# A change to a kernel

A Trainium2 kernel in Tile. Each change is traced through the code before it is run; then its result is given, and at the end why.

## The kernel

This version passes the check below.

~~~python
from contextlib import ExitStack
import heapq
import concourse.bass as bass
import concourse.tile as tile
from concourse import mybir
from concourse.masks import make_identity
from concourse._compat import with_exitstack
F32 = mybir.dt.float32
BF16 = mybir.dt.bfloat16
I32 = mybir.dt.int32
AF = mybir.ActivationFunctionType
ALU = mybir.AluOpType
AX = mybir.AxisListType
PSUM = bass.MemoryType.PSUM
P = 128
FAR = -(2.0**100)
LOWEST = -3.0e38
EPS = 1e-5
PE, DVE, ACT, POOL, SP = range(5)
LAG = {PE: 230, DVE: 140, ACT: 150, POOL: 100, SP: 4000}
SLOTS = {"b8": (8, 3), "b4": (11, 4), "b2": (12, 4), "b1": (10, 2), "ps": (8, 2), "tiny": (1000, 0)}
DEPTH = 3
PERIOD = 110000
class Later:
    def __init__(self, kind, name, shape, dtype=F32):
        self.kind, self.name, self.shape, self.dtype = kind, name, shape, dtype
        self.real = None
        self.log = []
        self.left = 0
        self.owner = None
    def __getitem__(self, index):
        index = index if isinstance(index, tuple) else (index,)
        box = []
        for k, n in enumerate(self.shape):
            i = index[k] if k < len(index) else slice(None)
            box.append((i, i + 1) if isinstance(i, int) else i.indices(n)[:2])
        return Ref(self, index, tuple(box))
    @property
    def all(self):
        return self[()]
class Ref:
    def __init__(self, of, index, box, views=()):
        self.of, self.index, self.box, self.views = of, index, box, views
    def view(self, f):
        return Ref(self.of, self.index, self.box, self.views + (f,))
    def ap(self):
        a = self.of.real[self.index] if self.index else self.of.real
        for f in self.views:
            a = f(a)
        return a
class Piece:
    __slots__ = ("engine", "ns", "run", "after", "then", "waits", "ready", "tiles", "key", "graph", "start", "tail", "args")
class Plan:
    def __init__(self):
        self.graphs = []
    def begin(self):
        self.pieces = []
        self.graphs.append(self.pieces)
    def add(self, engine, ns, outs, ins, run, holds=()):
        p = Piece()
        p.engine, p.ns, p.run, p.graph = engine, ns, run, len(self.graphs) - 1
        p.then, p.tiles, p.waits, p.ready, p.tail = [], [], 0, 0, 0
        p.args = [*outs, *ins]
        p.after = {}
        for refs, writes in ((ins, False), (outs, True)):
            for r in refs:
                if not isinstance(r, Ref):
                    continue
                t = r.of
                if t.kind == "":
                    continue
                if t.owner is None:
                    t.owner = p
                elif t.owner is not p:
                    p.after[id(t.owner)] = t.owner
                for box, q, wrote in t.log:
                    if (writes or wrote) and q is not p and all(a < d and c < b for (a, b), (c, d) in zip(box, r.box)):
                        p.after[id(q)] = q
                if writes:
                    t.log = [
                        e for e in t.log if not all(c <= a and b <= d for (a, b), (c, d) in zip(e[0], r.box))
                    ]
                t.log.append((r.box, p, writes))
                if t not in p.tiles:
                    p.tiles.append(t)
                    t.left += 1
        for t in holds:
            t.owner = p
            t.left += 1
            p.tiles.append(t)
        for q in p.after.values():
            q.then.append(p)
        self.pieces.append(p)
    def order(self):
        for b, pieces in enumerate(self.graphs):
            for p in reversed(pieces):
                p.tail = p.ns + max(
                    (q.tail + (LAG[p.engine] if q.engine != p.engine else 0) for q in p.then), default=0
                )
            for n, p in enumerate(pieces):
                p.waits = len(p.after)
                p.key = (b * PERIOD - p.tail, b, n)
        free = {k: n for k, (n, _) in SLOTS.items()}
        held = [dict.fromkeys(SLOTS, 0) for _ in self.graphs]
        undone = [len(g) for g in self.graphs]
        ready = [[] for _ in LAG]
        idle = [True] * len(LAG)
        events, n, oldest, admitted, done = [], 0, 0, 0, []
        def admit():
            nonlocal admitted
            while admitted < len(self.graphs) and admitted < oldest + DEPTH:
                for p in self.graphs[admitted]:
                    if p.waits == 0:
                        heapq.heappush(ready[p.engine], (p.key, p))
                admitted += 1
        def may(p):
            need = {}
            for t in p.tiles:
                if t.owner is p:
                    need[t.kind] = need.get(t.kind, 0) + 1
            for k, c in need.items():
                rest = free[k] - c
                if rest < 0:
                    return None
                if p.graph != oldest and rest < SLOTS[k][1] - held[oldest][k]:
                    return None
            return need
        admit()
        now = 0
        while True:
            for e in range(len(LAG)):
                if not idle[e]:
                    continue
                back = []
                while ready[e]:
                    key, p = heapq.heappop(ready[e])
                    need = may(p)
                    if need is None:
                        back.append((key, p))
                        continue
                    for k, c in need.items():
                        free[k] -= c
                        held[p.graph][k] += c
                    p.start = now
                    done.append(p)
                    idle[e] = False
                    n += 1
                    heapq.heappush(events, (now + p.ns, 0, n, e, None))
                    heapq.heappush(events, (now + p.ns + LAG[e], 1, n, e, p))
                    for q in p.then:
                        if q.engine == e:
                            n += 1
                            heapq.heappush(events, (now + p.ns, 2, n, e, q))
                    break
                for x in back:
                    heapq.heappush(ready[e], x)
            if not events:
                break
            now = events[0][0]
            while events and events[0][0] == now:
                _, kind, _, e, p = heapq.heappop(events)
                if kind == 0:
                    idle[e] = True
                    continue
                arrived = [p] if kind == 2 else [q for q in p.then if q.engine != e]
                for q in arrived:
                    q.waits -= 1
                    if q.waits == 0 and q.graph < admitted:
                        heapq.heappush(ready[q.engine], (q.key, q))
                if kind == 1:
                    for t in p.tiles:
                        t.left -= 1
                        if t.left == 0:
                            free[t.kind] += 1
                            held[p.graph][t.kind] -= 1
                    undone[p.graph] -= 1
                    while oldest < len(self.graphs) and undone[oldest] == 0:
                        oldest += 1
                        admit()
        if oldest < len(self.graphs):
            left = [p for p in self.graphs[oldest] if p not in done]
            raise RuntimeError(f"the plan is stuck: {free} {held[oldest]} {[[(t.name, t.kind) for t in p.tiles] + [p.waits] for p in left[:6]]}")
        self.end = now
        return done
@with_exitstack
def gat_stack(
    ctx: ExitStack,
    tc: tile.TileContext,
    x: bass.AP,
    adj: bass.AP,
    w0: bass.AP,
    a0: bass.AP,
    mlp1_w: bass.AP,
    mlp1_b: bass.AP,
    mlp2_w: bass.AP,
    mlp2_b: bass.AP,
    w_fc: bass.AP,
    a_fc: bass.AP,
    w_hand: bass.AP,
    a_hand: bass.AP,
    w2: bass.AP,
    a2: bass.AP,
    w3: bass.AP,
    a3: bass.AP,
    out: bass.AP,
):
    nc = tc.nc
    B, N, D = x.shape
    NT = N // P
    KD = D // P
    H = a0.shape[0]
    HD = D // H
    F = mlp1_w.shape[1]
    KF = F // P
    HF = F // 2
    const = ctx.enter_context(tc.tile_pool(name="const", bufs=1))
    sb = ctx.enter_context(tc.tile_pool(name="sb", bufs=1))
    small = ctx.enter_context(tc.tile_pool(name="small", bufs=8))
    ps = ctx.enter_context(tc.tile_pool(name="ps", bufs=SLOTS["ps"][0], space=PSUM))
    def sized(kind, name, shape, dtype=F32):
        return sb.tile(shape, dtype, name=name, tag=kind, bufs=SLOTS[kind][0])
    def take(t):
        if t.kind == "ps":
            t.real = ps.tile(t.shape, t.dtype, name=t.name, tag="ps")
        elif t.kind == "tiny":
            t.real = small.tile(t.shape, t.dtype, name=t.name)
        else:
            t.real = sized(t.kind, t.name, t.shape, t.dtype)
    ident = const.tile([P, P], F32, name="ident")
    make_identity(nc, ident)
    ones = const.tile([P, 2], F32, name="ones")
    nc.gpsimd.memset(ones, 1.0)
    minus1 = const.tile([P, 1], F32, name="minus1")
    nc.gpsimd.memset(minus1, -1.0)
    neg_half = const.tile([P, NT], F32, name="neg_half")
    nc.gpsimd.memset(neg_half, -0.5)
    def load_w(w, name, extra=0):
        k = w.shape[0] // P
        n = w.shape[1]
        t = const.tile([P, k, n + extra], F32, name=name)
        nc.sync.dma_start(out=t[:, :, :n], in_=w.rearrange("(k p) n -> p k n", p=P))
        return t
    def fold(dst, wt, n_heads, hd, a_row, which):
        for k in range(wt.shape[1]):
            prod = sized("b2", "prod", [P, n_heads, hd])
            nc.vector.tensor_tensor(
                prod,
                wt[:, k, : n_heads * hd].rearrange("p (h d) -> p h d", h=n_heads),
                a_row[:, :, which, :],
                ALU.mult,
            )
            nc.vector.tensor_reduce(dst[:, k, :], prod, AX.X, ALU.add)
    def bcast_row(a, n_heads, hd, name):
        t = sized("b4", "a_row_" + name, [P, n_heads, 2, hd])
        nc.scalar.dma_start(
            out=t.rearrange("p h s d -> p (h s d)"),
            in_=a.rearrange("x y -> (x y)").rearrange("(o n) -> o n", o=1).to_broadcast([P, n_heads * 2 * hd]),
        )
        return t
    w0x = load_w(w0, "w0x", 2 * H)
    ar = bcast_row(a0, H, HD, "0")
    fold(w0x[:, :, D : D + H], w0x, H, HD, ar, 0)
    fold(w0x[:, :, D + H : D + 2 * H], w0x, H, HD, ar, 1)
    adj_sb = sized("b8", "adj_sb", [P, NT, N], I32)
    nc.sync.dma_start(out=adj_sb, in_=adj.rearrange("(t p) j -> p t j", p=P))
    def transposed(m, name):
        mT = const.tile([P, NT, N], BF16, name="farT_" + name)
        for jt in range(NT):
            tr = ps.tile([P, N], F32, name="tr", tag="ps")
            for it in range(NT):
                nc.tensor.transpose(
                    tr[:, it * P : (it + 1) * P], m[:, it, jt * P : (jt + 1) * P], ident
                )
            nc.vector.tensor_copy(mT[:, jt, :], tr)
        return mT
    def masks(op, name):
        m = sized("b8", "m_" + name, [P, NT, N])
        nc.vector.tensor_scalar(m, adj_sb, 0.0, FAR, op, ALU.mult)
        some = const.tile([P, NT], F32, name="some_" + name)
        nc.vector.tensor_reduce(some, m, AX.X, ALU.max)
        lift = const.tile([P, NT], F32, name="lift_" + name)
        nc.vector.tensor_scalar(lift, some, -1.0, None, ALU.mult)
        nc.vector.tensor_scalar(some, some, 0.0, None, ALU.is_equal)
        mT = transposed(m, name)
        near = sized("b8", "near_" + name, [P, NT, N])
        far = const.tile([P, NT, N], BF16, name="far_" + name)
        for t in range(NT):
            nc.vector.tensor_scalar(near[:, t, :], m[:, t, :], some[:, t : t + 1], None, ALU.mult)
        nc.vector.tensor_copy(far, near)
        return m, mT, near, far, some, lift
    _, farT_nz, near, far_nz, some, lift_nz = masks(ALU.is_equal, "nz")
    farT_some = transposed(near, "some")
    m_pos, farT_pos, _, far_pos, _, lift_pos = masks(ALU.is_le, "pos")
    m_self = sized("b8", "m_self", [P, NT, N])
    nc.gpsimd.affine_select(
        out=m_self,
        in_=m_pos,
        pattern=[[P, NT], [-1, N]],
        compare_op=ALU.not_equal,
        fill=0.0,
        base=0,
        channel_multiplier=1,
    )
    farT_self = transposed(m_self, "self")
    w1 = load_w(mlp1_w, "w1")
    b1 = const.tile([P, KF], F32, name="b1")
    nc.scalar.dma_start(out=b1, in_=mlp1_b.rearrange("(k p) -> p k", p=P))
    wfc = const.tile([P, KF, 2, HF + 1], F32, name="wfc")
    for g in range(2):
        nc.sync.dma_start(
            out=wfc[:, :, g, :HF], in_=w_fc[:, g * HF : (g + 1) * HF].rearrange("(k p) n -> p k n", p=P)
        )
    ar = bcast_row(a_fc, 1, F, "fc")
    for s in range(2):
        for k in range(KF):
            prod = sized("b2", "prod", [P, 2, HF])
            nc.vector.tensor_tensor(
                prod,
                wfc[:, k, :, :HF],
                ar[:, 0, s, :].rearrange("p (g d) -> p g d", g=2),
                ALU.mult,
            )
            nc.vector.tensor_reduce(
                wfc[:, k, s, HF : HF + 1], prod.rearrange("p g d -> p (g d)"), AX.X, ALU.add
            )
    wm2 = load_w(mlp2_w, "wm2")
    b2 = const.tile([P, KD], F32, name="b2")
    nc.scalar.dma_start(out=b2, in_=mlp2_b.rearrange("(k p) -> p k", p=P))
    def load_gat(w, a, name):
        t = load_w(w, name, 2)
        ar = bcast_row(a, 1, D, name)
        fold(t[:, :, D : D + 1], t, 1, D, ar, 0)
        fold(t[:, :, D + 1 : D + 2], t, 1, D, ar, 1)
        return t
    whx = load_gat(w_hand, a_hand, "whx")
    w2x = load_gat(w2, a2, "w2x")
    w3x = load_gat(w3, a3, "w3x")
    plan = Plan()
    do = plan.add
    def dve(n):
        return 70 + 1.04 * n
    def act(n, pointers=0):
        return 45 + 0.9 * n + 80 * pointers
    def mm_ns(n):
        return 2 * max(110, 4 + 0.83 * n)
    def copy(engine, dst, src, n):
        if engine == ACT:
            do(ACT, act(n), [dst], [src], nc.scalar.copy)
        else:
            do(DVE, dve(n), [dst], [src], nc.vector.tensor_copy)
    def transposes(dst, srcs, holds=()):
        def run(o, *parts):
            return [nc.tensor.transpose(o[:, n * P : (n + 1) * P], a, ident) for n, a in enumerate(parts)]
        do(PE, 110 * len(srcs), [dst], srcs, run, holds)
    def product(dst, lhs, rhs, n, holds=()):
        nk = len(lhs)
        def run(o, *parts):
            return [
                nc.tensor.matmul(o, lhsT=parts[k], rhs=parts[nk + k], start=(k == 0), stop=(k == nk - 1))
                for k in range(nk)
            ]
        do(PE, nk * mm_ns(n), [dst], lhs + rhs, run, holds)
    def whole(t):
        r = Later("", "", t.shape)
        r.real = t
        return r
    W0, W1, WFC, WM2, WH, W2, W3 = (whole(t) for t in (w0x, w1, wfc, wm2, whx, w2x, w3x))
    def layernorm_relu_T(xt):
        stats = Later("tiny", "stats", [P, NT, 6])
        mv = Later("tiny", "mv", [P, NT, 2])
        rstd = Later("tiny", "rstd", [P, NT])
        shift = Later("tiny", "shift", [P, NT])
        h = Later("b4", "h", [P, NT, D])
        hT = Later("b4", "hT", [P, KD, N])
        for t in range(NT):
            do(DVE, 312, [stats[:, t, :]], [xt[:, t, :]], nc.vector.bn_stats)
        for t in range(NT):
            do(DVE, 90, [mv[:, t, :]], [stats[:, t, :]], nc.vector.bn_aggr)
        do(POOL, 200, [rstd.all], [mv[:, :, 1]], lambda o, a: nc.gpsimd.tensor_scalar(o, a, EPS, None, ALU.add))
        do(POOL, 1020, [rstd.all], [rstd.all], lambda o, a: nc.gpsimd.tensor_tensor(o, a, neg_half, ALU.pow))
        do(
            DVE,
            95,
            [shift.all],
            [mv[:, :, 0], rstd.all],
            lambda o, a, b: nc.vector.scalar_tensor_tensor(o, a, -1.0, b, ALU.mult, ALU.mult),
        )
        for t in range(NT):
            do(
                ACT,
                493,
                [h[:, t, :]],
                [xt[:, t, :], shift[:, t : t + 1], rstd[:, t : t + 1]],
                lambda o, a, m, s: nc.scalar.activation(o, a, AF.Relu, bias=m, scale=s),
            )
        for k in range(KD):
            tr = Later("ps", "tr", [P, N])
            transposes(tr.all, [h[:, t, k * P : (k + 1) * P] for t in range(NT)], () if k else [hT])
            copy(ACT if k % 2 == 0 else DVE, hT[:, k, :], tr.all, N)
        return hT
    def spread(cols, holds=()):
        row = Later("ps", "row", [P, N])
        transposes(row.all, [cols(t).view(lambda a: a.to_broadcast([P, P])) for t in range(NT)], holds)
        return row
    def peaks(t_col, far, peak):
        row = spread(t_col)
        for it in range(NT):
            left = Later("b1", "left", [P, N], BF16)
            def run(o, junk, a, it=it):
                return nc.vector.tensor_tensor_reduce(
                    out=junk,
                    in0=a,
                    in1=far[:, it, :],
                    scale=1.0,
                    scalar=LOWEST,
                    op0=ALU.add,
                    op1=ALU.max,
                    accum_out=o,
                )
            do(DVE, 700, [peak(it), left.all], [row.all], run)
    def score_columns(s, t, peak, lift, slope, shape):
        u, top, ca, cb, cc, ct = (Later("tiny", n, [P, *shape]) for n in ("u", "top", "ca", "cb", "cc", "ct"))
        stt = nc.vector.scalar_tensor_tensor
        do(DVE, 95, [u.all], [s, peak], lambda o, a, b: nc.vector.tensor_tensor(o, a, b, ALU.add))
        do(DVE, 95, [top.all], [u.all], lambda o, a: stt(o, a, slope, a, ALU.mult, ALU.max))
        if lift is not None:
            do(DVE, 95, [top.all], [top.all], lambda o, a: nc.vector.tensor_tensor(o, a, lift, ALU.subtract))
        do(DVE, 95, [ca.all], [s, top.all], lambda o, a, b: nc.vector.tensor_tensor(o, a, b, ALU.subtract))
        do(DVE, 95, [cb.all], [s, top.all], lambda o, a, b: stt(o, a, slope, b, ALU.mult, ALU.subtract))
        do(POOL, 200, [cc.all], [t], lambda o, a: nc.gpsimd.tensor_scalar(o, a, 1.0 - slope, None, ALU.mult))
        do(POOL, 200, [ct.all], [t], lambda o, a: nc.gpsimd.tensor_scalar(o, a, slope, None, ALU.mult))
        return ca, cb, cc, ct
    def weights_T(ca, cb, cc, ct, farT, even):
        rb = Later("b2", "rb", [P, N])
        pt = Later("b8", "pt", [P, NT, N])
        row_b = spread(cb, [rb, pt])
        copy(ACT, rb.all, row_b.all, N)
        row_a = spread(ca)
        for jt in range(NT):
            y = Later("b2", "y", [P, N])
            do(
                DVE,
                655,
                [y.all],
                [row_a.all, cc(jt), rb.all],
                lambda o, a, c, b: nc.vector.scalar_tensor_tensor(o, a, c, b, ALU.add, ALU.max),
            )
            if even:
                g = Later("b2", "g", [P, N])
                def mask(o, g, c, y, jt=jt):
                    return [
                        nc.gpsimd.tensor_scalar(g, farT[:, jt, :], 1.0, c, ALU.mult, ALU.add),
                        nc.gpsimd.tensor_tensor(o, y, g, ALU.add),
                    ]
                do(POOL, 1880, [y.all, g.all], [ct(jt), y.all], mask)
                do(ACT, 536, [pt[:, jt, :]], [y.all], lambda o, a: nc.scalar.activation(o, a, AF.Exp))
            else:
                def mask(o, y, jt=jt):
                    return nc.gpsimd.tensor_tensor(o, y, farT[:, jt, :], ALU.add)
                do(POOL, 1224, [y.all], [y.all], mask)
                do(
                    ACT,
                    624,
                    [pt[:, jt, :]],
                    [y.all, ct(jt)],
                    lambda o, a, c: nc.scalar.activation(o, a, AF.Exp, bias=c),
                )
        return pt
    def project(srcT, wx, n, holds=()):
        nk = srcT.shape[1]
        for t in range(NT):
            mm = Later("ps", "mm", [P, n])
            product(
                mm.all,
                [srcT[:, k, t * P : (t + 1) * P] for k in range(nk)],
                [wx(k) for k in range(nk)],
                n,
                holds if t == 0 else (),
            )
            yield t, mm
    def gat(srcT, wx, far, farT, lift, slope, own, finish):
        v = Later("b4", "v", [P, NT, D + 3])
        do(POOL, 80, [v[:, :, 0:1]], [srcT.all], lambda o, _: nc.gpsimd.memset(o, 1.0))
        for t, mm in project(srcT, lambda k: wx[:, k, : D + 2], D + 2):
            copy(ACT if t % 2 == 0 else DVE, v[:, t, 1 : D + 3], mm.all, D + 2)
        peak = Later("tiny", "peak", [P, NT])
        peaks(lambda t: v[:, t, D + 2 : D + 3], far, lambda it: peak[:, it : it + 1])
        if own:
            do(DVE, 95, [peak.all], [peak.all], lambda o, a: nc.vector.tensor_tensor(o, a, lift, ALU.subtract))
            do(
                DVE,
                95,
                [peak.all],
                [peak.all, v[:, :, D + 2]],
                lambda o, a, b: nc.vector.tensor_tensor(o, a, b, ALU.max),
            )
        cols = score_columns(v[:, :, D + 1], v[:, :, D + 2], peak.all, None if own else lift, slope, [NT])
        pt = weights_T(*(lambda t, c=c: c[:, t : t + 1] for c in cols), farT, not own)
        for it in range(NT):
            mm = Later("ps", "mm", [P, D + 1])
            product(
                mm.all,
                [pt[:, jt, it * P : (it + 1) * P] for jt in range(NT)],
                [v[:, jt, : D + 1] for jt in range(NT)],
                D + 1,
            )
            rden = Later("tiny", "rden", [P, 1])
            do(DVE, 90, [rden.all], [mm[:, 0:1]], nc.vector.reciprocal)
            finish(it, mm[:, 1 : D + 1], rden.all)
    def gat_heads(srcT, wx, far, farT, slope, finish):
        v = Later("b4", "vh", [P, NT, H, HD + 1])
        st = Later("tiny", "st", [P, 2, H, NT])
        do(POOL, 80, [v[:, :, :, 0:1]], [srcT.all], lambda o, _: nc.gpsimd.memset(o, 1.0))
        for t, mm in project(srcT, lambda k: wx[:, k, : D + 2 * H], D + 2 * H):
            copy(ACT, v[:, t, :, 1 : HD + 1], mm[:, :D].view(lambda a: a.rearrange("p (h d) -> p h d", h=H)), D)
            do(
                DVE,
                95,
                [st[:, :, :, t]],
                [mm[:, D : D + 2 * H].view(lambda a: a.rearrange("p (s h) -> p s h", s=2))],
                nc.vector.tensor_copy,
            )
        z = Later("b4", "zh", [P, NT, H, HD])
        peak = Later("tiny", "peak_h", [P, H, NT])
        for hd in range(H):
            peaks(lambda t: st[:, 1, hd, t : t + 1], far, lambda it: peak[:, hd, it : it + 1])
        cols = score_columns(st[:, 0], st[:, 1], peak.all, None, slope, [H, NT])
        for hd in range(H):
            pt = weights_T(*(lambda t, c=c: c[:, hd, t : t + 1] for c in cols), farT, False)
            mm = Later("ps", "mmh", [P, NT, HD + 1])
            for it in range(NT):
                product(
                    mm[:, it, :],
                    [pt[:, jt, it * P : (it + 1) * P] for jt in range(NT)],
                    [v[:, jt, hd, :] for jt in range(NT)],
                    HD + 1,
                    () if hd or it else [z],
                )
            rden = Later("tiny", "rdenh", [P, NT, 1])
            do(DVE, 100, [rden.all], [mm[:, :, 0:1]], nc.vector.reciprocal)
            do(
                DVE,
                95,
                [rden[:, :, 0]],
                [rden[:, :, 0]],
                lambda o, a: nc.vector.tensor_tensor(o, a, some, ALU.mult),
            )
            do(
                DVE,
                335,
                [z[:, :, hd, :]],
                [mm[:, :, 1 : HD + 1], rden.all],
                lambda o, a, r: nc.vector.tensor_tensor(o, a, r.to_broadcast([P, NT, HD]), ALU.mult),
            )
        for it in range(NT):
            finish(it, z[:, it].view(lambda a: a.rearrange("p h d -> p (h d)")), 1.0)
    def full_gat_T(srcT):
        stt = nc.vector.scalar_tensor_tensor
        hfc = Later("b8", "hfc", [P, NT, 2, HF + 1])
        for g in range(2):
            for t, mm in project(srcT, lambda k: WFC[:, k, g, :], HF + 1, () if g else [hfc]):
                copy(ACT if t % 2 == 0 else DVE, hfc[:, t, g, :], mm.all, HF + 1)
        s, t = hfc[:, :, 0, HF], hfc[:, :, 1, HF]
        row = spread(lambda t: hfc[:, t, 1, HF : HF + 1])
        tmax = Later("tiny", "tmax", [P, 1])
        do(DVE, dve(N), [tmax.all], [row.all], lambda o, a: nc.vector.tensor_reduce(o, a, AX.X, ALU.max))
        c = Later("tiny", "c", [P, 4, NT])
        u = Later("tiny", "uf", [P, NT])
        top = Later("tiny", "topf", [P, NT])
        do(DVE, 95, [u.all], [s, tmax.all], lambda o, a, m: nc.vector.tensor_scalar(o, a, m, None, ALU.add))
        do(DVE, 95, [top.all], [u.all], lambda o, a: stt(o, a, 0.2, a, ALU.mult, ALU.max))
        do(DVE, 95, [c[:, 0, :]], [u.all, top.all], lambda o, a, b: nc.vector.tensor_tensor(o, a, b, ALU.subtract))
        do(DVE, 95, [c[:, 1, :]], [u.all, top.all], lambda o, a, b: stt(o, a, 0.2, b, ALU.mult, ALU.subtract))
        do(DVE, 95, [c[:, 2, :]], [t, tmax.all], lambda o, a, m: nc.vector.tensor_scalar(o, a, m, None, ALU.subtract))
        do(DVE, 95, [c[:, 3, :]], [c[:, 2, :]], lambda o, a: nc.vector.tensor_scalar(o, a, 0.2, None, ALU.mult))
        do(ACT, 120, [c.all], [c.all], lambda o, a: nc.scalar.activation(o, a, AF.Exp))
        pt = Later("b8", "ptf", [P, NT, N])
        r_row = spread(lambda t: c[:, 0, t : t + 1], [pt])
        q_row = spread(lambda t: c[:, 1, t : t + 1])
        for jt in range(NT):
            ra = Later("b2", "ra", [P, N])
            do(
                ACT,
                570,
                [ra.all],
                [r_row.all, c[:, 2, jt : jt + 1]],
                lambda o, a, k: nc.scalar.activation(o, a, AF.Copy, scale=k),
            )
            do(
                DVE,
                665,
                [pt[:, jt, :]],
                [q_row.all, c[:, 3, jt : jt + 1], ra.all],
                lambda o, a, k, b: stt(o, a, k, b, ALU.mult, ALU.max),
            )
        dn = Later("ps", "dn", [P, NT, 2])
        for it in range(NT):
            product(dn[:, it, :], [pt[:, jt, it * P : (it + 1) * P] for jt in range(NT)], [whole(ones).all] * NT, 2)
        rden = Later("tiny", "rdenf", [P, NT])
        do(DVE, 95, [rden.all], [dn[:, :, 0]], nc.vector.reciprocal)
        rd = Later("b2", "rd", [P, N])
        rd_row = spread(lambda t: rden[:, t : t + 1], [rd])
        copy(ACT, rd.all, rd_row.all, N)
        for f in range(KF):
            mm = Later("ps", "mm", [P, N])
            g, at = divmod(f * P, HF)
            product(
                mm.all, [hfc[:, jt, g, at : at + P] for jt in range(NT)], [pt[:, jt, :] for jt in range(NT)], N
            )
            z = Later("b2", "zf", [P, N])
            e = Later("b2", "ef", [P, N])
            o = srcT[:, f, :]
            do(DVE, 600, [z.all], [mm.all, rd.all], lambda o, a, b: nc.vector.tensor_tensor(o, a, b, ALU.mult))
            do(ACT, 536, [e.all], [z.all], lambda o, a: nc.scalar.activation(o, a, AF.Exp))
            do(DVE, 340, [e.all], [e.all], lambda o, a: nc.vector.tensor_scalar(o, a, 1.0, None, ALU.min))
            do(ACT, 624, [e.all], [e.all], lambda o, a: nc.scalar.activation(o, a, AF.Exp, bias=minus1))
            do(DVE, 602, [z.all], [z.all, o], lambda o, a, b: stt(o, a, 0.0, b, ALU.max, ALU.add))
            do(DVE, 602, [o], [e.all, z.all], lambda o, a, b: stt(o, a, -1.0, b, ALU.add, ALU.add))
    def dense_relu_T(srcT, w, b, name, kind):
        nk, nf = srcT.shape[1], w.shape[2] // P
        o = Later(kind, name, [P, nf, N])
        for f in range(nf):
            mm = Later("ps", "mm", [P, N])
            product(
                mm.all, [w[:, k, f * P : (f + 1) * P] for k in range(nk)], [srcT[:, k, :] for k in range(nk)], N, () if f else [o]
            )
            def run(o, a, f=f):
                return nc.scalar.activation(o, a, AF.Relu, bias=b[:, f : f + 1])
            do(ACT, 580, [o[:, f, :]], [mm.all], run)
        return o
    def exp_and_relu(z, scale):
        e, r = Later("b1", "ez", [P, D]), Later("b1", "rz", [P, D])
        ns = 360 if isinstance(scale, Ref) else 306
        for o, f in ((e, AF.Exp), (r, AF.Relu)):
            do(ACT, ns, [o.all], [z, scale], lambda o, a, s=scale, f=f: nc.scalar.activation(o, a, f, scale=s))
        return e.all, r.all
    def add_elu(xt):
        def finish(it, z, scale):
            stt = nc.vector.scalar_tensor_tensor
            e, r = exp_and_relu(z, scale)
            xi = xt[:, it, :]
            do(DVE, 335, [e], [e, xi], lambda o, a, b: stt(o, a, 1.0, b, ALU.min, ALU.add))
            do(DVE, 335, [xi], [r, e], lambda o, a, b: stt(o, a, -1.0, b, ALU.add, ALU.add))
        return finish
    def add_relu_elu_elu(xt, res):
        def finish(it, z, scale):
            stt = nc.vector.scalar_tensor_tensor
            e, r = exp_and_relu(z, scale)
            xi = xt[:, it, :]
            do(DVE, 233, [e], [e], lambda o, a: nc.vector.tensor_scalar(o, a, 1.0, None, ALU.min))
            do(ACT, 408, [e], [e], lambda o, a: nc.scalar.activation(o, a, AF.Exp, bias=minus1))
            do(POOL, 707, [r], [r, res[:, it, :]], lambda o, a, b: nc.gpsimd.tensor_tensor(o, a, b, ALU.add))
            do(DVE, 343, [e], [e, r], lambda o, a, b: stt(o, a, -1.0, b, ALU.add, ALU.add))
            do(DVE, 343, [xi], [e, xi], lambda o, a, b: stt(o, a, 0.0, b, ALU.max, ALU.add))
        return finish
    def add_relu(xt):
        def finish(it, z, scale):
            r = Later("b1", "rz", [P, D])
            xi = xt[:, it, :]
            do(ACT, 360, [r.all], [z, scale], lambda o, a, s: nc.scalar.activation(o, a, AF.Relu, scale=s))
            do(POOL, 707, [xi], [xi, r.all], lambda o, a, b: nc.gpsimd.tensor_tensor(o, a, b, ALU.add))
        return finish
    for b in range(B):
        plan.begin()
        xt = Later("b4", "xt", [P, NT, D])
        def load(o, b=b):
            return nc.sync.dma_start(out=o, in_=x[b].rearrange("(t p) f -> p t f", p=P))
        def store(a, b=b):
            return nc.sync.dma_start(out=out[b].rearrange("(t p) f -> p t f", p=P), in_=a)
        do(SP, 100, [xt.all], [], load)
        hT = layernorm_relu_T(xt)
        gat_heads(hT, W0, far_nz, farT_some, 0.2, add_elu(xt))
        hT = layernorm_relu_T(xt)
        o1 = dense_relu_T(hT, W1, b1, "out1T", "b8")
        full_gat_T(o1)
        o3 = dense_relu_T(o1, WM2, b2, "out3T", "b4")
        res = Later("b4", "res", [P, NT, D])
        for t in range(0, NT, 2):
            tr = Later("ps", "tr", [P, 2 * D])
            transposes(
                tr.all, [o3[:, k, (t + i) * P : (t + i + 1) * P] for i in range(2) for k in range(KD)], () if t else [res]
            )
            copy(ACT, res[:, t : t + 2, :], tr.all.view(lambda a: a.rearrange("p (i f) -> p i f", i=2)), 2 * D)
        gat(o3, WH, far_pos, farT_pos, lift_pos, 0.2, False, add_relu_elu_elu(xt, res))
        hT = layernorm_relu_T(xt)
        gat(hT, W2, far_pos, farT_self, lift_pos, 0.2, True, add_elu(xt))
        hT = layernorm_relu_T(xt)
        gat(hT, W3, far_nz, farT_nz, lift_nz, 0.01, False, add_relu(xt))
        do(SP, 100, [], [xt.all], store)
    last = {}
    for p in plan.order():
        for t in p.tiles:
            if t.owner is p and t.real is None:
                take(t)
        made = p.run(*(r.ap() if isinstance(r, Ref) else r for r in p.args))
        for i in made if isinstance(made, list) else [made]:
            if p.engine in last:
                tc.add_manual_dep(
                    i.ins,
                    last[p.engine].ins.name,
                    mybir.DependencyInfo(mybir.DependencyClass.NoSync, mybir.DependencyReason.DATA),
                    reason="the plan",
                )
            last[p.engine] = i
_INS = [
    "x",
    "adj",
    "L0_gnn_W",
    "L0_gnn_a",
    "L1_gnn_mlp1_w",
    "L1_gnn_mlp1_b",
    "L1_gnn_mlp2_w",
    "L1_gnn_mlp2_b",
    "L1_gnn_W_fc",
    "L1_gnn_a_fc",
    "L1_gnn_W_hand",
    "L1_gnn_a_hand",
    "L2_gnn_W",
    "L2_gnn_a",
    "L3_gnn_W",
    "L3_gnn_a",
]
def kernel(**inputs):
    import numpy as _np
    import concourse.bacc as _bacc
    import concourse.tile as _tile
    from concourse import mybir as _mybir
    from concourse.bass_utils import run_bass_kernel_spmd as _run
    nc = _bacc.Bacc("TRN2", target_bir_lowering=False, num_devices=1)
    arrays, args = {}, []
    for name in _INS:
        a = _np.ascontiguousarray(inputs[name])
        arrays[f"in_{name}_dram"] = a
        args.append(
            nc.dram_tensor(f"in_{name}_dram", a.shape, _mybir.dt.from_np(a.dtype), kind="ExternalInput").ap()
        )
    args.append(nc.dram_tensor("out_0_dram", inputs["x"].shape, F32, kind="ExternalOutput").ap())
    with _tile.TileContext(nc) as tc:
        gat_stack(tc, *args)
    r = _run(nc, [arrays], core_ids=[0])
    return r.results[0]["out_0_dram"]
~~~

## The check

Each version is built for the chip and then run in the instruction-level simulator with its race detector on. The run must end, and the outputs must be finite and agree with the reference within bounds. A version can fail by a data race, a semaphore race, a deadlock, NaN or inf, wrong values, a read of memory that it has not written, or a refusal by the build. The simulator fills memory that was never written with NaN and refuses most reads of bytes that still belong to an earlier tile. Tile gives a tile its slot at its first write; tiles of one tag take their slots in the order in which the code first writes them, while other ready work may be reordered; a deadlock over slots is found when the kernel is built.

## Change 1, to the kernel above

~~~diff
--- before.py
+++ after.py
@@ -18,8 +18,8 @@
 EPS = 1e-5
 PE, DVE, ACT, POOL, SP = range(5)
 LAG = {PE: 230, DVE: 140, ACT: 150, POOL: 100, SP: 4000}
-SLOTS = {"b8": (8, 3), "b4": (11, 4), "b2": (12, 4), "b1": (10, 2), "ps": (8, 2), "tiny": (1000, 0)}
-DEPTH = 3
+SLOTS = {"b8": (8, 2), "b4": (12, 4), "b2": (14, 4), "b1": (10, 2), "ps": (8, 0), "tiny": (1000, 0)}
+DEPTH = 4
 PERIOD = 110000
 class Later:
     def __init__(self, kind, name, shape, dtype=F32):
@@ -49,15 +49,41 @@
             a = f(a)
         return a
 class Piece:
-    __slots__ = ("engine", "ns", "run", "after", "then", "waits", "ready", "tiles", "key", "graph", "start", "tail", "args")
+    __slots__ = ("engine", "ns", "run", "after", "then", "waits", "ready", "tiles", "key", "graph", "start", "tail", "args", "port")
+class Clock:
+    W = 3413
+    def __init__(self, model=True):
+        self.w, self.busy, self.full, self.model, self.half = 0, 0.0, True, model, 0
+    def roll(self, now):
+        while (self.w + 1) * self.W <= now:
+            u = self.busy / self.W
+            if not self.full: self.half += 1
+            self.full = u >= 0.4 if self.full else u >= 0.93
+            self.busy = 0.0
+            self.w += 1
+    def take(self, now, ns):
+        if not self.model: return ns
+        t = now
+        left = ns
+        while left > 0:
+            self.roll(t)
+            end = (self.w + 1) * self.W
+            rate = 1.0 if self.full else 0.5
+            d = min(end - t, left / rate)
+            self.busy += d
+            left -= d * rate
+            t += d
+            if left < 1e-6: break
+        return t - now
 class Plan:
     def __init__(self):
         self.graphs = []
     def begin(self):
         self.pieces = []
         self.graphs.append(self.pieces)
-    def add(self, engine, ns, outs, ins, run, holds=()):
+    def add(self, engine, ns, outs, ins, run, holds=(), port=None):
         p = Piece()
+        p.port = engine == POOL if port is None else port
         p.engine, p.ns, p.run, p.graph = engine, ns, run, len(self.graphs) - 1
         p.then, p.tiles, p.waits, p.ready, p.tail = [], [], 0, 0, 0
         p.args = [*outs, *ins]
@@ -105,6 +131,8 @@
         undone = [len(g) for g in self.graphs]
         ready = [[] for _ in LAG]
         idle = [True] * len(LAG)
+        port = 0
+        clock = self.clock = Clock()
         events, n, oldest, admitted, done = [], 0, 0, 0, []
         def admit():
             nonlocal admitted
@@ -134,7 +162,7 @@
                 back = []
                 while ready[e]:
                     key, p = heapq.heappop(ready[e])
-                    need = may(p)
+                    need = None if p.port and port > now else may(p)
                     if need is None:
                         back.append((key, p))
                         continue
@@ -142,15 +170,20 @@
                         free[k] -= c
                         held[p.graph][k] += c
                     p.start = now
+                    ns = p.ns
+                    if e == PE:
+                        ns = clock.take(now, ns)
+                    if p.port:
+                        port = now + ns
                     done.append(p)
                     idle[e] = False
                     n += 1
-                    heapq.heappush(events, (now + p.ns, 0, n, e, None))
-                    heapq.heappush(events, (now + p.ns + LAG[e], 1, n, e, p))
+                    heapq.heappush(events, (now + ns, 0, n, e, None))
+                    heapq.heappush(events, (now + ns + LAG[e], 1, n, e, p))
                     for q in p.then:
                         if q.engine == e:
                             n += 1
-                            heapq.heappush(events, (now + p.ns, 2, n, e, q))
+                            heapq.heappush(events, (now + ns, 2, n, e, q))
                     break
                 for x in back:
                     heapq.heappush(ready[e], x)
@@ -452,12 +485,12 @@
                         nc.gpsimd.tensor_scalar(g, farT[:, jt, :], 1.0, c, ALU.mult, ALU.add),
                         nc.gpsimd.tensor_tensor(o, y, g, ALU.add),
                     ]
-                do(POOL, 1880, [y.all, g.all], [ct(jt), y.all], mask)
+                do(POOL, 1940, [y.all, g.all], [ct(jt), y.all], mask)
                 do(ACT, 536, [pt[:, jt, :]], [y.all], lambda o, a: nc.scalar.activation(o, a, AF.Exp))
             else:
                 def mask(o, y, jt=jt):
                     return nc.gpsimd.tensor_tensor(o, y, farT[:, jt, :], ALU.add)
-                do(POOL, 1224, [y.all], [y.all], mask)
+                do(POOL, 1120, [y.all], [y.all], mask)
                 do(
                     ACT,
                     624,
@@ -612,10 +645,10 @@
             o = srcT[:, f, :]
             do(DVE, 600, [z.all], [mm.all, rd.all], lambda o, a, b: nc.vector.tensor_tensor(o, a, b, ALU.mult))
             do(ACT, 536, [e.all], [z.all], lambda o, a: nc.scalar.activation(o, a, AF.Exp))
-            do(DVE, 340, [e.all], [e.all], lambda o, a: nc.vector.tensor_scalar(o, a, 1.0, None, ALU.min))
+            do(DVE, 340, [e.all], [e.all], lambda o, a: nc.vector.tensor_scalar(o, a, 1.0, None, ALU.min), port=True)
             do(ACT, 624, [e.all], [e.all], lambda o, a: nc.scalar.activation(o, a, AF.Exp, bias=minus1))
-            do(DVE, 602, [z.all], [z.all, o], lambda o, a, b: stt(o, a, 0.0, b, ALU.max, ALU.add))
-            do(DVE, 602, [o], [e.all, z.all], lambda o, a, b: stt(o, a, -1.0, b, ALU.add, ALU.add))
+            do(DVE, 602, [z.all], [z.all, o], lambda o, a, b: stt(o, a, 0.0, b, ALU.max, ALU.add), port=True)
+            do(DVE, 602, [o], [e.all, z.all], lambda o, a, b: stt(o, a, -1.0, b, ALU.add, ALU.add), port=True)
     def dense_relu_T(srcT, w, b, name, kind):
         nk, nf = srcT.shape[1], w.shape[2] // P
         o = Later(kind, name, [P, nf, N])
@@ -639,19 +672,19 @@
             stt = nc.vector.scalar_tensor_tensor
             e, r = exp_and_relu(z, scale)
             xi = xt[:, it, :]
-            do(DVE, 335, [e], [e, xi], lambda o, a, b: stt(o, a, 1.0, b, ALU.min, ALU.add))
-            do(DVE, 335, [xi], [r, e], lambda o, a, b: stt(o, a, -1.0, b, ALU.add, ALU.add))
+            do(DVE, 335, [e], [e, xi], lambda o, a, b: stt(o, a, 1.0, b, ALU.min, ALU.add), port=True)
+            do(DVE, 335, [xi], [r, e], lambda o, a, b: stt(o, a, -1.0, b, ALU.add, ALU.add), port=True)
         return finish
     def add_relu_elu_elu(xt, res):
         def finish(it, z, scale):
             stt = nc.vector.scalar_tensor_tensor
             e, r = exp_and_relu(z, scale)
             xi = xt[:, it, :]
-            do(DVE, 233, [e], [e], lambda o, a: nc.vector.tensor_scalar(o, a, 1.0, None, ALU.min))
+            do(DVE, 233, [e], [e], lambda o, a: nc.vector.tensor_scalar(o, a, 1.0, None, ALU.min), port=True)
             do(ACT, 408, [e], [e], lambda o, a: nc.scalar.activation(o, a, AF.Exp, bias=minus1))
             do(POOL, 707, [r], [r, res[:, it, :]], lambda o, a, b: nc.gpsimd.tensor_tensor(o, a, b, ALU.add))
-            do(DVE, 343, [e], [e, r], lambda o, a, b: stt(o, a, -1.0, b, ALU.add, ALU.add))
-            do(DVE, 343, [xi], [e, xi], lambda o, a, b: stt(o, a, 0.0, b, ALU.max, ALU.add))
+            do(DVE, 343, [e], [e, r], lambda o, a, b: stt(o, a, -1.0, b, ALU.add, ALU.add), port=True)
+            do(DVE, 343, [xi], [e, xi], lambda o, a, b: stt(o, a, 0.0, b, ALU.max, ALU.add), port=True)
         return finish
     def add_relu(xt):
         def finish(it, z, scale):
~~~

### Trace

1. The diff, in order.
 - `SLOTS`: b8 stays 8 (reserve 3 to 2), b4 11 to 12, b2 12 to 14, b1 stays 10, ps stays 8 (reserve 2 to 0). `DEPTH` 3 to 4.
 - `Piece` gains the slot `port`; a class `Clock` is added; `Plan.add` takes `port`.
 - `order`: port test before `may`, PE time from `clock.take`, event times use `ns`.
 - `mask` costs: 1880 to 1940 and 1224 to 1120.
 - `port=True` on DVE pieces in `full_gat_T`, `add_elu` and `add_relu_elu_elu`.
 No instruction operand changes; only order, slot counts and graph overlap do.

2. Is the planner's new code sound Python? `p.port` is set in `add` for every piece and is listed in `__slots__`. `Clock.take` loops until `left` is spent; `roll` first moves `w` up to `t`, so `end` lies after `t`. `ns` is bound for every engine before use. The class reads no undefined name.

3. Can the port test lose a piece? `need = None if p.port and port > now else may(p)` puts it in `back`, which is pushed again. The port frees at `now + ns`, the same float as the event `(now + ns, 0, n, e, None)`. At that event `port > now` is false, so the piece is retried. Two events may share `n`, but their second field differs, so the heap never compares Pieces there.

4. Are data dependencies still kept? `done` grows only with pieces whose `waits` reached 0, and `waits` is set from `after`. The run loop emits in `done` order, so program order respects every read and write. Tile makes the semaphores from that order. The manual dependencies go from each instruction to the previous one on the same engine, along emission order, so they add no cycle.

5. Could "tiny" tiles run out with `DEPTH = 4`? The plan counts 1000, but `small` has 8 buffers per name. `rden` is the name with the most live tiles: one per `it`, up to 4 per graph. Each `rden` is written from `mm[:, 0:1]` and last read with `mm`, so it lives inside a live PSUM tile, of which there are 8. The names `u`, `ca`, `st`, `mv` and the like have about one live tile per graph, at most 4. No ninth tile is held.

6. Does ps reserve 0 make the plan stick? A younger graph may now take the last PSUM bank. Its readers need b2 (`y`, `ra`, `zf`), b1 (`left`, `ez`, `rz`), the b4 tile `v` or `vh`, tiny tiles, or nothing. `rb` and `pt` are held in advance by `spread(cb, [rb, pt])`. A stuck state needs eight banks whose readers all wait for slots. Two heads' `row_a` waiting for `y` leave other banks free. The schedule is deterministic but too long to run by hand; the raise `the plan is stuck` stays possible, not shown.

7. SBUF: b4 and b2 grow. What are the shapes? The PSUM tile `[P, N]` fp32 bounds N at 512, and the costs (655, 600) fit N = 512, so NT = 4. Cost 335 fits D = 256, KD = 2. `hfc` in b8 and `prod` in b2 fit HF = 256, F = 512, KF = 4. H: `mmh` `[P, NT, HD + 1]` must fit a 2 KiB bank, so 16·(HD+1) ≤ 2048, which rules out HD = 128. Hence H is at least 4.

8. Pool `sb`, bytes per partition, with H = 4.
 - b8: `hfc` 4·2·257·4 = 8224, times 8 = 65792.
 - b4: `vh` 4·4·65·4 = 4160, times 12 = 49920.
 - b2: 2048 times 14 = 28672.
 - b1: 1024 times 10 = 10240.
 Sum 154624. Before the change it was 146368, so growth is 8256.

9. Pool `const`, each tile rounded up to 32 bytes: ident 512, ones, minus1 and neg_half 96; w0x 2·264·4 = 2112; four farT and two far at 4096 = 24576; some and lift for two masks 128; w1 4096; b1 32; wfc 4·2·257·4 = 8224; wm2 4096; b2 32; whx, w2x, w3x at 2064 rounded to 2080 = 6240. Sum 50144.

10. Pool `small`, 8 buffers per name, rounded to 32: stats 96; mv, rstd, shift 96; u, top, ca, cb, cc, ct with `[P, 4, 4]` at 64 = 384; peak and rden 64; st 128; peak_h 64; rdenh 32; tmax 32; c 64; uf, topf, rdenf 96. Sum 1056, times 8 = 8448.

11. Total: 154624 + 50144 + 8448 = 213216. The Trainium skill's SBUF page gives 224 KiB active less 16 KiB of descriptor scratch, about 208 KiB usable: 229376 − 16384 = 212992. The total is 224 bytes over. The passing version was 204960, with about 8032 bytes spare; the growth of 8256 just exceeds that.

12. How firm is this? Without the rounding, const is 49924 and small 7104, total 211652, which would fit by about 1,200 bytes. Tile pads SBUF tiles to 32 bytes per partition, so the padded sum is the one that counts. H = 8 only enlarges `u` to `ct`, `st`, `peak_h`, `w0x` and `vh`, so the overrun would grow. All four pools are open for the whole kernel through `ctx.enter_context`, so no space is shared between them. Shapes are inferred, not printed, and that is the remaining doubt.

13. PSUM: 8 slots of one bank fill the 8 banks as before; no growth. Bank sharing between live tiles does not arise.

14. Weighing. The planner edits, port test, dependencies and tiny tiles close. The stuck plan is possible but not shown. The slot growth overruns SBUF by a few hundred bytes under the padding, on every schedule, and would be met when the pools are placed at the build. The forecast is a refusal for lack of space, with a pass next if the real limit or shapes are a little kinder.

Verdict before the run: the build refuses it (chance of passing: 36 in 100).

### Result

The version was refused by the build.

~~~text
ValueError: Not enough space for pool "small" with 8.25 kb per partition, max_allocated=0 in MemoryType.SB. There was 7.875 kb per partition left
  Pool allocated at kernel.py:251
  line 772, in kernel: gat_stack(tc, *args)
~~~

## Trying a fix

Step 11 already found it. Step 10's 1056 times 8 is the message's 8.25 kb for pool "small"; 7.875 kb is left, so 384 bytes are missing after the growth in `SLOTS`. Only `rden` and `rdenh` can need 8 buffers; the other names hold one tile per graph, at most 4.

~~~diff
--- before.py
+++ after.py
@@ -257,5 +257,6 @@
             t.real = ps.tile(t.shape, t.dtype, name=t.name, tag="ps")
         elif t.kind == "tiny":
-            t.real = small.tile(t.shape, t.dtype, name=t.name)
+            n = 8 if t.name in ("rden", "rdenh") else 6
+            t.real = small.tile(t.shape, t.dtype, name=t.name, tag=t.name, bufs=n)
         else:
             t.real = sized(t.kind, t.name, t.shape, t.dtype)
~~~

The names apart from `rden` and `rdenh` take 992 of the 1056 bytes, so two buffers fewer save 1984 and leave 6464, below the 8064 available. The plan and all of `SLOTS` stay as changed. Six buffers exceed the four graphs of `DEPTH`, and each layer's small tiles are read before the next layer writes. The remaining risk is a second fault behind the space refusal, such as a slot deadlock in the new order. Chance of passing: 88 in 100.

The patched version passed the check.

The run confirms that the pools now fit with `SLOTS` and `DEPTH` unchanged; the patched version was not run on a chip. It cures the fault and gives up two buffers for most names in `small`. That six suffice elsewhere than in this check was not tested. The forecast's "each layer's small tiles are read before the next layer writes" does not bound `rden` and `rdenh`, of which one layer writes several; both keep 8. Thirteen `"b2"` slots would also free 2048 bytes.

## Why change 1 failed

The rule that decides is the builder's space check: pools that are open together must fit side by side in a partition. The message states that check, and the 208 KiB behind it is from the Trainium skill's SBUF page. The line `tile_pool(name="small", bufs=8)` also stands in the passing kernel. There the lower counts in `SLOTS` left 16320 bytes, 7872 beyond the pool's need.

On a chip. The build refuses this version, so no program exists and nothing reaches a chip.

The trace in hindsight. Steps 8 to 11 decided it: the `sb` growth, the padded tiles and the 208 KiB limit.

Step 11 is false in "224 bytes over": the overrun is 384. Its "about 8032 bytes spare" is by the same measure 7872. Nothing in the printed code or the message accounts for the 160 bytes between its figures and the builder's.

The shapes of step 7 were inferred; the match of step 10's sum with the message supports NT = 4 and H = 4. The result settles the padding question of step 12 for `small`: the message reports the padded sum, not the unpadded 7104.

Step 6's stuck plan did not occur: the reported size counts the tiles that `take` makes in `small`, and `take` runs only after `plan.order()` has returned. The patched version also keeps the same `SLOTS` and `DEPTH`. Step 5's count of one live tile per graph for most names is what the patch rests on.

To carry over. When a change raises the slot counts of large tags in a nearly full SBUF, add up every open pool with each tile padded to 32 bytes per partition, including the pool of tiny tiles multiplied by its `bufs`. If the margin is a few hundred bytes, leave room for space that the printed code does not show.
